# A change to a kernel

A Trainium2 kernel in Tile. Each change is traced through the code before it is run; then its result is given, and at the end why.

## The reference

~~~python
import numpy as np
import jax
import jax.numpy as jnp
def _softmax(x, axis=-1):
    return jax.nn.softmax(x, axis=axis)
def _gelu(x):
    return jax.nn.gelu(x, approximate=True)
def _silu(x):
    return jax.nn.silu(x)
def _sigmoid(x):
    return jax.nn.sigmoid(x)
def _layernorm(x, axis=-1, eps=1e-05):
    m = jnp.mean(x, axis=axis, keepdims=True)
    v = jnp.var(x, axis=axis, keepdims=True)
    return (x - m) / jnp.sqrt(v + eps)
def _scatter_add(tgt, idx, src, axis=0):
    return tgt.at[idx].add(src)
def _segment_sum(src, seg, n):
    return jax.ops.segment_sum(src, seg, n)
kernel_name = 'mk_adaln_ffn_d1_seqx_r4_f74301'
def setup_inputs(seed: int=0):
    np.random.seed(seed)
    _w = jnp.asarray
    def _rec_inputs():
        import jax
        import jax.numpy as jnp
        _rk = jax.random.key(seed)
        x = -1.394e-06 + 0.9999 * jax.random.normal(jax.random.fold_in(_rk, 1), (16, 256, 512), jnp.float32)
        _lenS = 256 - jax.random.randint(jax.random.fold_in(_rk, 7), (16,), 0, max(1, 256 // 4) + 1, jnp.int32)
        _lenS2 = 256 - jax.random.randint(jax.random.fold_in(_rk, 8), (16,), 0, max(1, 256 // 4) + 1, jnp.int32)
        cond_2048 = -0.00499425 + 1.0058 * jax.random.normal(jax.random.fold_in(_rk, 11), (16, 512), jnp.float32)
        return (x, cond_2048)
    x, cond_2048 = _rec_inputs()
    def _L0_cond_setup():
        import jax, jax.numpy as jnp
        import numpy as np
        B, T, D = (16, 128, 512)
        key = jax.random.key(seed)
        k0, k1, k2, k3 = jax.random.split(key, 4)
        scale = 1.0 / np.sqrt(D)
        return {'initial_state': jax.random.normal(k0, (B, D), jnp.float32), 'inputs': jax.random.normal(k1, (B, T, D), jnp.float32), 'W_ih': jax.random.normal(k2, (D, 3 * D), jnp.float32) * scale, 'W_hh': jax.random.normal(k3, (D, 3 * D), jnp.float32) * scale, 'b_ih': jnp.zeros((3 * D,), jnp.float32), 'b_hh': jnp.zeros((3 * D,), jnp.float32)}
    _L0_cond_all = _L0_cond_setup()
    _L0_cond_in = {k: v for k, v in _L0_cond_all.items() if k in ('W_ih', 'W_hh', 'b_ih', 'b_hh')}
    del _L0_cond_all
    def _L0_ffn_setup():
        import jax, jax.numpy as jnp
        import numpy as np
        IN_F, OUT_F = (512, 512)
        N_EXPERTS, RANK, TOP_K = (8, 128, 2)
        key = jax.random.key(seed)
        k_x, k_r, k_a, k_b = jax.random.split(key, 4)
        hidden_states = jax.random.normal(k_x, (4, 1024, IN_F), dtype=jnp.float32)
        router_w = jax.random.normal(k_r, (IN_F, N_EXPERTS), dtype=jnp.float32) * IN_F ** (-0.5)
        Wa = jax.random.normal(k_a, (N_EXPERTS, IN_F, RANK), dtype=jnp.float32) * IN_F ** (-0.5)
        Wb = jax.random.normal(k_b, (N_EXPERTS, RANK, OUT_F), dtype=jnp.float32) * RANK ** (-0.5)
        return {'hidden_states': hidden_states, 'router_w': router_w, 'Wa': Wa, 'Wb': Wb}
    _L0_ffn_all = _L0_ffn_setup()
    _L0_ffn_in = {k: v for k, v in _L0_ffn_all.items() if k in ('router_w', 'Wa', 'Wb')}
    del _L0_ffn_all
    return {'x': x, 'cond_2048': cond_2048, 'L0_cond_W_ih': _L0_cond_in['W_ih'], 'L0_cond_W_hh': _L0_cond_in['W_hh'], 'L0_cond_b_ih': _L0_cond_in['b_ih'], 'L0_cond_b_hh': _L0_cond_in['b_hh'], 'L0_ffn_router_w': _L0_ffn_in['router_w'], 'L0_ffn_Wa': _L0_ffn_in['Wa'], 'L0_ffn_Wb': _L0_ffn_in['Wb']}
def reference(x, cond_2048, L0_cond_W_ih, L0_cond_W_hh, L0_cond_b_ih, L0_cond_b_hh, L0_ffn_router_w, L0_ffn_Wa, L0_ffn_Wb):
    import jax
    import jax.numpy as jnp
    def _L0_cond_ref(initial_state, inputs, W_ih, W_hh, b_ih, b_hh):
        import jax, jax.numpy as jnp
        import numpy as np
        B, T, D = (16, 128, 512)
        def cell(h, x):
            gi = x @ W_ih + b_ih
            gh = h @ W_hh + b_hh
            i_r, i_z, i_n = jnp.split(gi, 3, axis=-1)
            h_r, h_z, h_n = jnp.split(gh, 3, axis=-1)
            r = jax.nn.sigmoid(i_r + h_r)
            z = jax.nn.sigmoid(i_z + h_z)
            n = jnp.tanh(i_n + r * h_n)
            h_new = (1.0 - z) * n + z * h
            return (h_new, h_new)
        xs = jnp.swapaxes(inputs, 0, 1)
        _, hs = jax.lax.scan(cell, initial_state, xs)
        return jnp.swapaxes(hs, 0, 1)
    def _L0_ffn_ref(hidden_states, router_w, Wa, Wb):
        import jax, jax.numpy as jnp
        import numpy as np
        IN_F, OUT_F = (512, 512)
        N_EXPERTS, RANK, TOP_K = (8, 128, 2)
        B, S, D = hidden_states.shape
        x = hidden_states.reshape(-1, D)
        norm = jnp.maximum(jnp.linalg.norm(x, axis=-1, keepdims=True), 1e-12)
        router_logits = x / norm @ router_w
        routing_weights = jax.nn.softmax(router_logits.astype(jnp.float32), axis=-1)
        rw, selected_experts = jax.lax.top_k(routing_weights, TOP_K)
        rw = rw / jnp.sum(rw, axis=-1, keepdims=True)
        rw = rw.astype(hidden_states.dtype)
        combine = jnp.sum(jax.nn.one_hot(selected_experts, N_EXPERTS, dtype=rw.dtype) * rw[..., None], axis=1)
        out = jnp.zeros((x.shape[0], OUT_F), dtype=hidden_states.dtype)
        for e in range(N_EXPERTS):
            out = out + combine[:, e, None] * (x @ Wa[e] @ Wb[e])
        return out.reshape(B, S, OUT_F)
    x = x + _L0_ffn_ref(_L0_cond_ref(cond_2048, x, L0_cond_W_ih, L0_cond_W_hh, L0_cond_b_ih, L0_cond_b_hh), L0_ffn_router_w, L0_ffn_Wa, L0_ffn_Wb)
    return x
_drawn_inputs = setup_inputs
def setup_inputs(seed=0):
    import zlib
    import numpy as np
    out = dict(_drawn_inputs(seed))
    spreads = {'L0_cond_b_ih': (0.0, 0.1), 'L0_cond_b_hh': (0.0, 0.1)}
    factors = {}
    for name, (base, spread) in spreads.items():
        noise = np.random.default_rng([zlib.crc32(name.encode()), seed]).standard_normal(out[name].shape)
        drawn = base * np.exp(spread * noise) if base else spread * noise
        out[name] = jnp.asarray(drawn.astype(out[name].dtype))
    for name, factor in factors.items():
        out[name] = (out[name] * factor).astype(out[name].dtype)
    return out
~~~

## The kernel

This version passes the check below.

~~~python
from contextlib import ExitStack
import concourse.bass as bass
import concourse.tile as tile
from concourse import mybir
from concourse.masks import make_identity
from concourse._compat import with_exitstack
FP = mybir.dt.float32
AF = mybir.ActivationFunctionType
ALU = mybir.AluOpType
AX = mybir.AxisListType
PSUM = bass.MemoryType.PSUM
P = 128
TS = 8
NG = 3
@with_exitstack
def gru_moe_kernel(
    ctx: ExitStack,
    tc: tile.TileContext,
    x: bass.AP,
    cond: bass.AP,
    w_ih: bass.AP,
    w_hh: bass.AP,
    b_ih: bass.AP,
    b_hh: bass.AP,
    router_w: bass.AP,
    wa: bass.AP,
    wb: bass.AP,
    out: bass.AP,
):
    nc = tc.nc
    B, T, D = x.shape
    E, _, R = wa.shape
    NJ = D // P
    NQ = P // 32
    NB = T // TS
    NM = TS // 2
    G = 3 * D
    HE = E // 2
    const = ctx.enter_context(tc.tile_pool(name="const", bufs=1))
    xp = ctx.enter_context(tc.tile_pool(name="xp", bufs=3))
    xtp = ctx.enter_context(tc.tile_pool(name="xtp", bufs=3))
    stp = ctx.enter_context(tc.tile_pool(name="stp", bufs=3))
    moe = ctx.enter_context(tc.tile_pool(name="moe", bufs=2))
    ps_g = ctx.enter_context(tc.tile_pool(name="ps_g", bufs=1, space=PSUM))
    ps_b = ctx.enter_context(tc.tile_pool(name="ps_b", bufs=4, space=PSUM))
    ps_r = ctx.enter_context(tc.tile_pool(name="ps_r", bufs=1, space=PSUM))
    def big(name):
        return ps_b.tile([P, 512], FP, tag="big", name=name)
    xs = {}
    def load_x(i):
        xt = xp.tile([P, NM, P], FP, tag="x", name=f"x_{i}")
        for j in range(NJ):
            for s in range(2):
                p0 = 32 * j + 16 * s
                nc.sync.dma_start(
                    xt[p0 : p0 + B],
                    x[:, i * TS + s : (i + 1) * TS : 2, j * P : (j + 1) * P],
                )
        xs[i] = xt
    load_x(0)
    h0 = const.tile([P, P], FP, name="h0")
    nc.vector.memset(h0, 0.0)
    for j in range(NJ):
        nc.scalar.dma_start(
            h0[32 * j + 16 : 32 * j + 32, :], cond[:, j * P : (j + 1) * P]
        )
    bias = const.tile([P, 4, P], FP, name="bias")
    bhh = const.tile([P, 2, P], FP, name="bhh")
    for j in range(NJ):
        q32 = slice(32 * j, 32 * j + 32)
        bi = b_ih.rearrange("(g j d) -> j g d", g=3, j=NJ)[j]
        bh = b_hh.rearrange("(g j d) -> j g d", g=3, j=NJ)[j]
        nc.scalar.dma_start(bias[q32, 1:4, :], bi[None].broadcast_to([32, 3, P]))
        nc.scalar.dma_start(bhh[q32], bh[None, 0:2].broadcast_to([32, 2, P]))
        nc.scalar.dma_start(bias[q32, 0:1, :], bh[None, 2:3].broadcast_to([32, 1, P]))
    nc.vector.tensor_add(bias[:, 1:3, :], bias[:, 1:3, :], bhh)
    wih = const.tile([P, NQ, G], FP, name="wih")
    for j in range(NJ):
        nc.sync.dma_start(
            wih[32 * j : 32 * j + 32, :, :],
            w_ih[j * P : (j + 1) * P, :].rearrange("(q c) n -> c q n", c=32),
        )
    whh = const.tile([P, NQ, G], FP, name="whh")
    for j in range(NJ):
        src = w_hh[j * P : (j + 1) * P, :].rearrange("(q c) n -> c q n", c=32)
        nc.sync.dma_start(whh[32 * j : 32 * j + 32, :, D:G], src[:, :, 0 : 2 * D])
        nc.sync.dma_start(whh[32 * j : 32 * j + 32, :, 0:D], src[:, :, 2 * D : G])
    load_x(1)
    wr_sb = const.tile([P, NQ, E], FP, name="wr_sb")
    wa_sb = const.tile([P, NQ, E, R], FP, name="wa_sb")
    for j in range(NJ):
        nc.sync.dma_start(
            wr_sb[32 * j : 32 * j + 32, :, :],
            router_w[j * P : (j + 1) * P, :].rearrange("(q c) e -> c q e", c=32),
        )
        for q in range(NQ):
            d0 = j * P + q * 32
            nc.sync.dma_start(
                wa_sb[32 * j : 32 * j + 32, q, :, :],
                wa[:, d0 : d0 + 32, :].rearrange("e c r -> c e r"),
            )
    wb_sb = const.tile([P, E, D], FP, name="wb_sb")
    nc.sync.dma_start(wb_sb, wb.rearrange("e r f -> r e f"))
    zero = const.tile([P, 512], FP, name="zero")
    nc.gpsimd.memset(zero, 0.0)
    ones = const.tile([P, 1], FP, name="ones")
    nc.gpsimd.memset(ones, 1.0)
    half = const.tile([P, 1], FP, name="half")
    nc.gpsimd.memset(half, 0.5)
    ident = const.tile([P, P], FP, name="ident")
    make_identity(nc, ident)
    hists = []
    for n in range(3):
        hist = const.tile([P, TS, NQ, 48], FP, name=f"hist_{n}")
        nc.gpsimd.memset(hist, 0.0)
        hists.append(hist)
    gates = []
    for n in range(NG):
        g = ps_g.tile([P, 512], FP, name=f"g_{n}")
        for j in range(NJ):
            nc.tensor.matmul(
                g[32 * j : 32 * j + 32, :], lhsT=zero[:, 0:32], rhs=zero,
                start=True, stop=True,
            )
        gates.append(g)
    xts = {}
    def seed(m):
        if m < T // 2:
            nc.scalar.copy(gates[m % NG], bias.rearrange("p g d -> p (g d)"))
    def trans_x(m):
        if m < T // 2:
            xt = xtp.tile([P, NQ, 32], FP, tag="xT", name=f"xT_{m}")
            nc.vector.transpose(
                xt.rearrange("p q c -> p (q c)"), xs[m // NM][:, m % NM, :]
            )
            xts[m] = xt
    def gate_in(m, q):
        for j in range(NJ):
            nc.tensor.matmul(
                gates[m % NG][32 * j : 32 * j + 32, P:512].rearrange(
                    "p (g d) -> p g d", g=3
                ),
                lhsT=xts[m][:, q, :],
                rhs=wih[:, q, :].rearrange("p (g j d) -> p g j d", g=3, j=NJ)[
                    :, :, j, :
                ],
                start=False,
                stop=(q == NQ - 1),
                skip_group_check=True,
            )
    class Moe:
        def __init__(self, i, hist):
            self.i, self.hist = i, hist
            self.ps = {}
        def prep(self):
            i = self.i
            hc = moe.tile([P, NQ, P], FP, tag="hc", name=f"hc_{i}")
            for q in range(NQ):
                nc.gpsimd.tensor_copy(
                    hc[:, q, :].rearrange("p (b t) -> p b t", t=TS),
                    self.hist[:, :, q, 16:32].rearrange("p t b -> p b t"),
                )
            sq = moe.tile([P, NQ, P], FP, tag="sq", name=f"sq_{i}")
            nc.gpsimd.tensor_mul(sq, hc, hc)
            self.hc, self.sq = hc, sq
            self.xr = moe.tile([P, D], FP, tag="xr", name=f"xr_{i}")
            nc.sync.dma_start(self.xr, x[:, i * TS : (i + 1) * TS, :])
        def route(self):
            i = self.i
            rt = ps_r.tile([P, 512], FP, tag="rt", name=f"rt_{i}")
            for q in range(NQ):
                nc.tensor.matmul(
                    rt[:, 0:E], lhsT=self.hc[:, q, :], rhs=wr_sb[:, q, :],
                    start=(q == 0), stop=(q == NQ - 1),
                )
            for q in range(NQ):
                nc.tensor.matmul(
                    rt[:, E : E + 1], lhsT=self.sq[:, q, :], rhs=ones,
                    start=(q == 0), stop=(q == NQ - 1),
                )
            self.rt = rt
        def soft1(self):
            i = self.i
            lg = moe.tile([P, E + 1], FP, tag="lg", name=f"lg_{i}")
            nc.vector.tensor_copy(lg, self.rt[:, 0 : E + 1])
            nrm = moe.tile([P, 1], FP, tag="nrm", name=f"nrm_{i}")
            nc.gpsimd.tensor_tensor(nrm, lg[:, E : E + 1], half, ALU.pow)
            self.lg, self.nrm = lg, nrm
        def soft2(self):
            i, lg = self.i, self.lg
            rn = moe.tile([P, 1], FP, tag="rn", name=f"rn_{i}")
            nc.vector.tensor_scalar_max(rn, self.nrm, 1e-12)
            nc.vector.reciprocal(rn, rn)
            ls = moe.tile([P, E], FP, tag="ls", name=f"ls_{i}")
            nc.vector.tensor_scalar_mul(ls, lg[:, 0:E], rn)
            mx = moe.tile([P, 1], FP, tag="mx", name=f"mx_{i}")
            nc.vector.reduce_max(mx, ls, axis=AX.X)
            nc.vector.tensor_scalar_mul(mx, mx, -1.0)
            ex = moe.tile([P, E], FP, tag="ex", name=f"ex_{i}")
            sm = moe.tile([P, 1], FP, tag="sm", name=f"sm_{i}")
            nc.scalar.activation(ex, ls, AF.Exp, bias=mx, accum_out=sm)
            self.ex, self.sm = ex, sm
        def soft3(self):
            i = self.i
            pr = moe.tile([P, 14], FP, tag="pr", name=f"pr_{i}")
            nc.gpsimd.memset(pr[:, E:14], 2.0)
            rs = moe.tile([P, 1], FP, tag="rs", name=f"rs_{i}")
            nc.vector.reciprocal(rs, self.sm)
            nc.vector.tensor_scalar_mul(pr[:, 0:E], self.ex, rs)
            m8 = moe.tile([P, 8], FP, tag="m8", name=f"m8_{i}")
            nc.vector.max(m8, pr)
            rp = moe.tile([P, 14], FP, tag="rp", name=f"rp_{i}")
            nc.vector.match_replace(rp, m8, pr, 0.0)
            s2 = moe.tile([P, 1], FP, tag="s2", name=f"s2_{i}")
            nc.vector.tensor_add(s2, m8[:, 6:7], m8[:, 7:8])
            nc.vector.reciprocal(s2, s2)
            cb = moe.tile([P, E], FP, tag="cb", name=f"cb_{i}")
            nc.vector.tensor_sub(cb, pr[:, 0:E], rp[:, 0:E])
            nc.vector.tensor_scalar_mul(cb, cb, s2)
            self.cb = cb
            self.a = moe.tile([P, E, R], FP, tag="a", name=f"a_{i}")
            self.aT = moe.tile([P, E, P], FP, tag="aT", name=f"aT_{i}")
        def down(self, s, q):
            if q == 0:
                self.ps["a", s] = big(f"a_ps_{self.i}_{s}")
            for c in range(NJ):
                c32 = slice(32 * c, 32 * c + 32)
                nc.tensor.matmul(
                    self.ps["a", s][c32, :],
                    lhsT=self.hc[:, q, c32],
                    rhs=wa_sb[:, q, s * HE : (s + 1) * HE, :].rearrange(
                        "p e r -> p (e r)"
                    ),
                    start=(q == 0),
                    stop=(q == NQ - 1),
                )
        def scale(self, s):
            e4 = slice(s * HE, (s + 1) * HE)
            nc.vector.tensor_mul(
                self.a[:, e4, :],
                self.ps.pop(("a", s)).rearrange("p (e r) -> p e r", e=HE),
                self.cb[:, e4, None].broadcast_to([P, HE, R]),
            )
        def trans(self, s):
            ps = big(f"aT_ps_{self.i}_{s}")
            for k in range(HE):
                nc.tensor.transpose(
                    ps[:, k * P : (k + 1) * P], self.a[:, s * HE + k, :], ident
                )
            self.ps["t", s] = ps
        def evict(self, s):
            nc.scalar.copy(
                self.aT[:, s * HE : (s + 1) * HE, :].rearrange("p e t -> p (e t)"),
                self.ps.pop(("t", s)),
            )
        def up(self, e):
            if e == 0:
                self.ps["o"] = big(f"o_ps_{self.i}")
            for c in range(NJ):
                c32 = slice(32 * c, 32 * c + 32)
                nc.tensor.matmul(
                    self.ps["o"][c32, :],
                    lhsT=self.aT[:, e, c32],
                    rhs=wb_sb[:, e, :],
                    start=(e == 0),
                    stop=(e == E - 1),
                )
        def store(self):
            i = self.i
            o = moe.tile([P, D], FP, tag="o", name=f"o_{i}")
            nc.vector.tensor_add(o, self.ps.pop("o"), self.xr)
            nc.sync.dma_start(out[:, i * TS : (i + 1) * TS, :], o)
        PE = [
            [],
            [("route",)],
            [("down", 0, 0), ("down", 0, 1)],
            [("down", 0, 2), ("down", 0, 3)],
            [("down", 1, 0), ("down", 1, 1)],
            [("down", 1, 2), ("down", 1, 3), ("trans", 0)],
            [("trans", 1), ("up", 0), ("up", 1)],
            [("up", 2), ("up", 3)],
            [("up", 4), ("up", 5)],
            [("up", 6), ("up", 7)],
        ]
        AFTER = [
            [("prep",)],
            [("soft1",)],
            [("soft2",)],
            [("soft3",)],
            [("scale", 0)],
            [("evict", 0), ("scale", 1)],
            [("evict", 1)],
            [],
            [],
            [("store",)],
        ]
    def h_in(hist, t):
        return hist[:, t, :, 0:32] if t % 2 == 0 else hist[:, t, :, 16:48]
    def step(i, t, hT, hrow):
        g = gates[(i * NM + t // 2) % NG]
        for q in range(NQ):
            for j in range(NJ):
                nc.tensor.matmul(
                    g[32 * j : 32 * j + 32, 0 : 3 * P].rearrange(
                        "p (g d) -> p g d", g=3
                    ),
                    lhsT=hT[:, q, :],
                    rhs=whh[:, q, :].rearrange("p (g j d) -> p g j d", g=3, j=NJ)[
                        :, :, j, :
                    ],
                    start=False,
                    stop=(q == NQ - 1),
                    skip_group_check=True,
                )
        rz = stp.tile([P, 2 * P], FP, tag="rz", name=f"rz_{i}_{t}")
        nc.scalar.activation(rz, g[:, P : 3 * P], AF.Tanh, scale=0.5)
        n = stp.tile([P, P], FP, tag="n", name=f"n_{i}_{t}")
        nc.vector.scalar_tensor_tensor(
            n, rz[:, 0:P], 1.0, g[:, 0:P], ALU.add, ALU.mult
        )
        nc.vector.scalar_tensor_tensor(
            n, n, 0.5, g[:, 3 * P : 4 * P], ALU.mult, ALU.add
        )
        nc.scalar.activation(n, n, AF.Tanh)
        zh = stp.tile([P, P], FP, tag="zh", name=f"zh_{i}_{t}")
        nc.vector.scalar_tensor_tensor(
            zh, rz[:, P : 2 * P], 1.0, hrow, ALU.add, ALU.mult
        )
        zc = stp.tile([P, P], FP, tag="zc", name=f"zc_{i}_{t}")
        nc.vector.tensor_scalar(zc, rz[:, P : 2 * P], -0.5, 0.5, ALU.mult, ALU.add)
        nc.vector.tensor_mul(n, n, zc)
        hn = stp.tile([P, P], FP, tag="hn", name=f"hn_{i}_{t}")
        nc.vector.scalar_tensor_tensor(hn, zh, 0.5, n, ALU.mult, ALU.add)
        hist = hists[i % 3]
        lo = 16 if t % 2 == 0 else 0
        nc.vector.transpose(
            hist[:, t, :, lo : lo + 32], hn.rearrange("p (q c) -> p q c", q=NQ)
        )
        return h_in(hist, t)
    def back(hT, name):
        hrow = stp.tile([P, P], FP, tag="h", name=name)
        nc.vector.transpose(hrow.rearrange("p (q c) -> p q c", q=NQ), hT)
        return hrow
    h0T = const.tile([P, NQ, 48], FP, name="h0T")
    nc.gpsimd.memset(h0T, 0.0)
    nc.vector.transpose(h0T[:, :, 0:32], h0.rearrange("p (q c) -> p q c", q=NQ))
    hT = h0T[:, :, 16:48]
    hrow = back(hT, "h_first")
    seed(0)
    seed(1)
    trans_x(0)
    trans_x(1)
    for q in range(NQ):
        gate_in(0, q)
    blocks = []
    for i in range(NB):
        if i + 2 < NB:
            load_x(i + 2)
        for t in range(TS):
            m = i * NM + t // 2
            hT = step(i, t, hT, hrow)
            if m + 1 < T // 2:
                for q in (0, 1) if t % 2 == 0 else (2, 3):
                    gate_in(m + 1, q)
            for b in blocks:
                b.age += 1
                for what, *args in b.PE[b.age]:
                    getattr(b, what)(*args)
            hrow = back(hT, f"h_{i}_{t}")
            for b in blocks:
                for what, *args in b.AFTER[b.age]:
                    getattr(b, what)(*args)
            blocks = [b for b in blocks if b.age + 1 < len(b.PE)]
            if t % 2 == 0:
                trans_x(m + 2)
            else:
                seed(m + 2)
        b = Moe(i, hists[i % 3])
        b.age = -1
        blocks.append(b)
    while blocks:
        for b in blocks:
            b.age += 1
            for what, *args in b.PE[b.age] + b.AFTER[b.age]:
                getattr(b, what)(*args)
        blocks = [b for b in blocks if b.age + 1 < len(b.PE)]
_INS = [
    "x",
    "cond_2048",
    "L0_cond_W_ih",
    "L0_cond_W_hh",
    "L0_cond_b_ih",
    "L0_cond_b_hh",
    "L0_ffn_router_w",
    "L0_ffn_Wa",
    "L0_ffn_Wb",
]
_OUTS = [((16, 256, 512), "float32")]
def kernel(**inputs):
    import numpy as _np
    import concourse.bacc as _bacc
    import concourse.tile as _tile
    from concourse import mybir as _mybir
    from concourse.bass_utils import run_bass_kernel_spmd as _run
    nc = _bacc.Bacc("TRN2", target_bir_lowering=False, num_devices=1)
    arrays, args = {}, []
    for name in _INS:
        a = _np.ascontiguousarray(inputs[name])
        arrays[f"in_{name}_dram"] = a
        args.append(
            nc.dram_tensor(
                f"in_{name}_dram", a.shape, _mybir.dt.from_np(a.dtype), kind="ExternalInput"
            ).ap()
        )
    for i, (shape, dtype) in enumerate(_OUTS):
        dt = _mybir.dt.from_np(_np.dtype(dtype))
        args.append(nc.dram_tensor(f"out_{i}_dram", shape, dt, kind="ExternalOutput").ap())
    with _tile.TileContext(nc) as tc:
        gru_moe_kernel(tc, *args)
    r = _run(nc, [arrays], core_ids=[0])
    got = tuple(r.results[0][f"out_{i}_dram"] for i in range(len(_OUTS)))
    return got[0]
~~~

## The check

Each version is built for the chip and then run in the instruction-level simulator with its race detector on. The run must end, and the outputs must be finite and agree with the reference within bounds. A version can fail by a data race, a semaphore race, a deadlock, NaN or inf, wrong values, a read of memory that it has not written, or a refusal by the build. The simulator fills memory that was never written with NaN and refuses most reads of bytes that still belong to an earlier tile. Tile gives a tile its slot at its first write; tiles of one tag take their slots in the order in which the code first writes them, while other ready work may be reordered; a deadlock over slots is found when the kernel is built. The race detector takes semaphore waits and drains, with what follows from them, as order. Queue order serves between TensorE's matmuls and transposes, except in the row-tile case below; on another engine it does not order a compute instruction's write after an earlier compute instruction's read, whatever the distance. It also counts as data races, when nothing orders them, two engines on one PSUM bank and 32-partition quadrant, reads included; two matmuls from different row tiles of one tiling mode into one bank and quadrant; and two Pool instructions in which different Q7 cores both read or both write the same 16 partitions, the cores being counted from each operand's start partition. A wait on an engine's compute instruction covers its earlier compute instructions. Most reads of SBUF or PSUM bytes last written under another tensor's name are refused, padding included.

## Change 1, to the kernel above

~~~diff
--- before.py
+++ after.py
@@ -2,9 +2,10 @@
 import concourse.bass as bass
 import concourse.tile as tile
 from concourse import mybir
-from concourse.masks import make_identity
+from concourse.masks import make_identity, make_upper_triangular
 from concourse._compat import with_exitstack
 FP = mybir.dt.float32
+I32 = mybir.dt.int32
 AF = mybir.ActivationFunctionType
 ALU = mybir.AluOpType
 AX = mybir.AxisListType
@@ -12,6 +13,8 @@
 P = 128
 TS = 8
 NG = 3
+CHUNKS = [6, 9, 7, 4, 2]
+LAG = 11
 @with_exitstack
 def gru_moe_kernel(
     ctx: ExitStack,
@@ -40,6 +43,15 @@
     xp = ctx.enter_context(tc.tile_pool(name="xp", bufs=3))
     xtp = ctx.enter_context(tc.tile_pool(name="xtp", bufs=3))
     stp = ctx.enter_context(tc.tile_pool(name="stp", bufs=3))
+    rwp = ctx.enter_context(tc.tile_pool(name="rwp", bufs=2))
+    chk = ctx.enter_context(tc.tile_pool(name="chk", bufs=2))
+    slb = ctx.enter_context(tc.tile_pool(name="slb", bufs=3))
+    dram = ctx.enter_context(
+        tc.tile_pool(name="dram", bufs=2, space=bass.MemoryType.DRAM)
+    )
+    dramc = ctx.enter_context(
+        tc.tile_pool(name="dramc", bufs=1, space=bass.MemoryType.DRAM)
+    )
     moe = ctx.enter_context(tc.tile_pool(name="moe", bufs=2))
     ps_g = ctx.enter_context(tc.tile_pool(name="ps_g", bufs=1, space=PSUM))
     ps_b = ctx.enter_context(tc.tile_pool(name="ps_b", bufs=4, space=PSUM))
@@ -101,6 +113,13 @@
             )
     wb_sb = const.tile([P, E, D], FP, name="wb_sb")
     nc.sync.dma_start(wb_sb, wb.rearrange("e r f -> r e f"))
+    wa_rows = dramc.tile([E * P, NQ * R], FP, name="wa_rows")
+    for e in range(E):
+        nc.sync.dma_start(
+            wa_rows[e * P : (e + 1) * P, :].rearrange("p (q r) -> p q r", q=NQ),
+            wa_sb[:, :, e, :],
+        )
+    wb_rows = wb.rearrange("e r f -> (e r) f")
     zero = const.tile([P, 512], FP, name="zero")
     nc.gpsimd.memset(zero, 0.0)
     ones = const.tile([P, 1], FP, name="ones")
@@ -109,6 +128,34 @@
     nc.gpsimd.memset(half, 0.5)
     ident = const.tile([P, P], FP, name="ident")
     make_identity(nc, ident)
+    upper = const.tile([P, P], FP, name="upper")
+    make_upper_triangular(nc, upper, val=1.0, diag=False)
+    ones_sq = const.tile([P, P], FP, name="ones_sq")
+    nc.gpsimd.memset(ones_sq, 1.0)
+    KM = max(CHUNKS)
+    SM = max((2 * P * k + (P - 1) * E) // P for k in CHUNKS)
+    pages = const.tile([P, KM], FP, name="pages")
+    for k in range(KM):
+        nc.gpsimd.memset(pages[:, k : k + 1], float(P * k))
+    count = const.tile([P, SM], FP, name="count")
+    for k in range(SM):
+        nc.gpsimd.memset(count[:, k : k + 1], float(k))
+    before = const.tile([P, E, E], FP, name="before")
+    nc.gpsimd.memset(before, 0.0)
+    for e in range(1, E):
+        nc.gpsimd.memset(before[:, e, 0:e], 1.0)
+    x_slots = []
+    for n in range(2):
+        xd = dramc.tile([SM * P, D], FP, name=f"x_slots_{n}")
+        nc.sync.dma_start(
+            xd.rearrange("(p k) f -> p k f", p=P),
+            zero[:, None, :].broadcast_to([P, SM, D]),
+        )
+        x_slots.append(xd)
+    pidx_i = const.tile([P, 1], I32, name="pidx_i")
+    nc.gpsimd.iota(pidx_i, pattern=[[0, 1]], base=0, channel_multiplier=1)
+    pidx = const.tile([P, 1], FP, name="pidx")
+    nc.gpsimd.tensor_copy(pidx, pidx_i)
     hists = []
     for n in range(3):
         hist = const.tile([P, TS, NQ, 48], FP, name=f"hist_{n}")
@@ -148,6 +195,323 @@
                 stop=(q == NQ - 1),
                 skip_group_check=True,
             )
+    def softmax(i, lg, nrm):
+        rn = moe.tile([P, 1], FP, tag="rn", name=f"rn_{i}")
+        nc.vector.tensor_scalar_max(rn, nrm, 1e-12)
+        nc.vector.reciprocal(rn, rn)
+        ls = moe.tile([P, E], FP, tag="ls", name=f"ls_{i}")
+        nc.vector.tensor_scalar_mul(ls, lg[:, 0:E], rn)
+        mx = moe.tile([P, 1], FP, tag="mx", name=f"mx_{i}")
+        nc.vector.reduce_max(mx, ls, axis=AX.X)
+        nc.vector.tensor_scalar_mul(mx, mx, -1.0)
+        ex = moe.tile([P, E], FP, tag="ex", name=f"ex_{i}")
+        sm = moe.tile([P, 1], FP, tag="sm", name=f"sm_{i}")
+        nc.scalar.activation(ex, ls, AF.Exp, bias=mx, accum_out=sm)
+        return ex, sm
+    def top2(i, ex, sm, mask, cb):
+        pr = moe.tile([P, 14], FP, tag="pr", name=f"pr_{i}")
+        nc.gpsimd.memset(pr[:, E:14], 2.0)
+        rs = moe.tile([P, 1], FP, tag="rs", name=f"rs_{i}")
+        nc.vector.reciprocal(rs, sm)
+        nc.vector.tensor_scalar_mul(pr[:, 0:E], ex, rs)
+        m8 = moe.tile([P, 8], FP, tag="m8", name=f"m8_{i}")
+        nc.vector.max(m8, pr)
+        rp = moe.tile([P, 14], FP, tag="rp", name=f"rp_{i}")
+        nc.vector.match_replace(rp, m8, pr, -1.0)
+        s2 = moe.tile([P, 1], FP, tag="s2", name=f"s2_{i}")
+        nc.vector.tensor_add(s2, m8[:, 6:7], m8[:, 7:8])
+        nc.vector.reciprocal(s2, s2)
+        nc.vector.tensor_scalar(mask, rp[:, 0:E], 0.0, None, ALU.is_lt)
+        nc.vector.scalar_tensor_tensor(cb, pr[:, 0:E], s2, mask, ALU.mult, ALU.mult)
+    class Chunk:
+        def __init__(self, c, k):
+            self.c, self.k = c, k
+            self.n_slabs = (2 * P * k + (P - 1) * E) // P
+            self.mask = chk.tile([P, KM + 1, E], FP, tag="mask", name=f"mask_{c}")
+            self.pre = chk.tile([P, KM + 1, E], FP, tag="pre", name=f"pre_{c}")
+            self.cb = chk.tile([P, KM, E], FP, tag="cb", name=f"cb_{c}")
+            nc.gpsimd.memset(self.pre[:, 0, :], 0.0)
+            nc.gpsimd.memset(self.mask[:, k, :], 0.0)
+            self.x = x_slots[c % 2]
+            self.y = dramc.tile([self.n_slabs * P, D], FP, name=f"y_slots_{c}")
+            self.rows = []
+        def ranks(self):
+            c, k = self.c, self.k
+            ps = ps_r.tile([P, 512], FP, tag="rt", name=f"rank_{c}")
+            n = k * E
+            nc.tensor.matmul(
+                ps[:, 0 : n + E], lhsT=ones_sq,
+                rhs=self.pre[:, 0 : k + 1, :].rearrange("p k e -> p (k e)"),
+                start=True, stop=False,
+            )
+            nc.tensor.matmul(
+                ps[:, 0 : n + E], lhsT=upper,
+                rhs=self.mask[:, 0 : k + 1, :].rearrange("p k e -> p (k e)"),
+                start=False, stop=True,
+            )
+            self.rank = chk.tile([P, KM + 1, E], FP, tag="rank", name=f"rk_{c}")
+            nc.vector.tensor_copy(
+                self.rank[:, 0 : k + 1, :].rearrange("p k e -> p (k e)"),
+                ps[:, 0 : n + E],
+            )
+        def places(self):
+            c, k, S = self.c, self.k, self.n_slabs
+            full = chk.tile([P, E, KM], FP, tag="full", name=f"full_{c}")
+            nc.vector.tensor_tensor(
+                full[:, :, 0:k],
+                self.rank[:, k, :, None].broadcast_to([P, E, k]),
+                pages[:, None, 0:k].broadcast_to([P, E, k]),
+                ALU.is_gt,
+            )
+            t8 = chk.tile([P, E], FP, tag="t8", name=f"t8_{c}")
+            nc.vector.reduce_sum(t8, full[:, :, 0:k], axis=AX.X)
+            tri = chk.tile([P, E, E], FP, tag="tri", name=f"tri_{c}")
+            nc.vector.tensor_tensor(
+                tri, before, t8[:, None, :].broadcast_to([P, E, E]), ALU.mult
+            )
+            first = chk.tile([P, E], FP, tag="first", name=f"first_{c}")
+            nc.vector.reduce_sum(first, tri, axis=AX.X)
+            slot = chk.tile([P, KM, E], FP, tag="slot", name=f"slot_{c}")
+            sv = slot[:, 0:k, :]
+            nc.vector.scalar_tensor_tensor(
+                sv, first[:, None, :].broadcast_to([P, k, E]), float(P),
+                self.rank[:, 0:k, :], ALU.mult, ALU.add,
+            )
+            nc.vector.scalar_tensor_tensor(
+                sv, sv, 1.0, self.mask[:, 0:k, :], ALU.add, ALU.mult
+            )
+            self.hi = chk.tile([P, KM], FP, tag="hi", name=f"hi_{c}")
+            nc.vector.reduce_max(self.hi[:, 0:k], sv, axis=AX.X)
+            lo = chk.tile([P, KM], FP, tag="lo", name=f"lo_{c}")
+            nc.vector.reduce_sum(lo[:, 0:k], sv, axis=AX.X)
+            nc.vector.tensor_sub(lo[:, 0:k], lo[:, 0:k], self.hi[:, 0:k])
+            self.idx = []
+            for v, what in ((self.hi, "ihi"), (lo, "ilo")):
+                ix = chk.tile([P, KM], I32, tag=what, name=f"{what}_{c}")
+                nc.vector.tensor_scalar(
+                    ix[:, 0:k], v[:, 0:k], -1.0, 0.0, ALU.add, ALU.max
+                )
+                self.idx.append(ix)
+            self.t8, self.first, self.sv = t8, first, sv
+        def experts(self):
+            c, k, S = self.c, self.k, self.n_slabs
+            end = chk.tile([P, E], FP, tag="end", name=f"end_{c}")
+            nc.vector.tensor_add(end, self.first, self.t8)
+            past = chk.tile([P, SM, E - 1], FP, tag="past", name=f"past_{c}")
+            nc.vector.tensor_tensor(
+                past[:, 0:S, :],
+                end[:, None, 0 : E - 1].broadcast_to([P, S, E - 1]),
+                count[:, 0:S, None].broadcast_to([P, S, E - 1]),
+                ALU.is_le,
+            )
+            ef = chk.tile([P, SM], FP, tag="ef", name=f"ef_{c}")
+            nc.vector.reduce_sum(ef[:, 0:S], past[:, 0:S, :], axis=AX.X)
+            self.wrow = chk.tile([P, SM], I32, tag="wrow", name=f"wrow_{c}")
+            nc.vector.tensor_scalar(
+                self.wrow[:, 0:S], ef[:, 0:S], float(P), pidx, ALU.mult, ALU.add
+            )
+            eq = chk.tile([P, KM, E], FP, tag="eq", name=f"eq_{c}")
+            nc.vector.tensor_tensor(
+                eq[:, 0:k, :], self.sv,
+                self.hi[:, 0:k, None].broadcast_to([P, k, E]), ALU.is_equal,
+            )
+            nc.vector.tensor_mul(eq[:, 0:k, :], eq[:, 0:k, :], self.cb[:, 0:k, :])
+            whi = chk.tile([P, KM], FP, tag="whi", name=f"whi_{c}")
+            nc.vector.reduce_sum(whi[:, 0:k], eq[:, 0:k, :], axis=AX.X)
+            wlo = chk.tile([P, KM], FP, tag="wlo", name=f"wlo_{c}")
+            nc.vector.reduce_sum(wlo[:, 0:k], self.cb[:, 0:k, :], axis=AX.X)
+            nc.vector.tensor_sub(wlo[:, 0:k], wlo[:, 0:k], whi[:, 0:k])
+            self.w = [whi, wlo]
+        def fetch(self, k):
+            ht = moe.tile([P, D], FP, tag="ht2", bufs=2, name=f"ht2_{self.c}_{k}")
+            nc.sync.dma_start(ht, self.rows[k].rearrange("b t d -> (b t) d"))
+            self.ht = getattr(self, "ht", {})
+            self.ht[k] = ht
+        def scatter(self, k):
+            for ix in self.idx:
+                ins = nc.gpsimd.indirect_dma_start(
+                    out=self.x[:, :],
+                    out_offset=bass.IndirectOffsetOnAxis(ap=ix[:, k : k + 1], axis=0),
+                    in_=self.ht[k][:, :],
+                    in_offset=None,
+                    bounds_check=SM * P - 1,
+                    oob_is_err=False,
+                ).ins
+                key = f"scatter_{self.c}"
+                if self.started:
+                    tc.declare_no_dep(ins, group=key, reason="different slots")
+                tc.add_to_no_dep_group(key, ins)
+                self.started = True
+        started = False
+        def tables(self):
+            k = self.k
+            PE = [[] for _ in range(6)] + [[("ranks",)]]
+            AFTER = [[] for _ in range(7)]
+            AFTER[6] = [("places",), ("fetch", 0), ("fetch", 1)]
+            AFTER.append([("experts",)] + [("scatter", 0), ("scatter", 1)])
+            for n in range(2, k, 2):
+                AFTER[-1] += [("fetch", m) for m in (n, n + 1) if m < k]
+                AFTER.append([("scatter", m) for m in (n, n + 1) if m < k])
+            PE += [[] for _ in range(len(AFTER) - len(PE))]
+            self.PE, self.AFTER = PE, AFTER
+    class Route:
+        def __init__(self, i, hist, rows, chunk, k):
+            self.i, self.hist, self.rows = i, hist, rows
+            self.chunk, self.k = chunk, k
+        def keep(self):
+            hd = dram.tile([B, TS, D], FP, tag="H", bufs=14, name=f"H_{self.i}")
+            for j in range(NJ):
+                for s in range(2):
+                    p0 = 32 * j + 16 * s
+                    nc.sync.dma_start(
+                        hd[:, s:TS:2, j * P : (j + 1) * P],
+                        self.rows[p0 : p0 + B, s:TS:2, :],
+                    )
+            self.chunk.rows.append(hd)
+        def fetch(self):
+            self.ht = moe.tile([P, D], FP, tag="ht", name=f"ht_{self.i}")
+            nc.sync.dma_start(
+                self.ht, self.chunk.rows[self.k].rearrange("b t d -> (b t) d")
+            )
+        def logits(self):
+            rt = ps_r.tile([P, 512], FP, tag="rt", name=f"rt_{self.i}")
+            for q in range(NQ):
+                nc.tensor.matmul(
+                    rt[:, 0:E],
+                    lhsT=self.hc[:, q, :], rhs=wr_sb[:, q, :],
+                    start=(q == 0), stop=(q == NQ - 1),
+                )
+            self.rt = rt
+        def gather(self):
+            self.hc = moe.tile([P, NQ, P], FP, tag="hc", name=f"hc_{self.i}")
+            for q in range(NQ):
+                nc.gpsimd.tensor_copy(
+                    self.hc[:, q, :].rearrange("p (b t) -> p b t", t=TS),
+                    self.hist[:, :, q, 16:32].rearrange("p t b -> p b t"),
+                )
+        def soft0(self):
+            self.lg = moe.tile([P, E], FP, tag="lgs", name=f"lg_{self.i}")
+            nc.vector.tensor_copy(self.lg, self.rt[:, 0:E])
+        def norm(self):
+            i = self.i
+            junk = moe.tile([P, D], FP, tag="junk", bufs=1, name=f"junk_{i}")
+            ss = moe.tile([P, 1], FP, tag="ss", name=f"ss_{i}")
+            nc.scalar.activation(junk, self.ht, AF.Square, accum_out=ss)
+            self.nrm = moe.tile([P, 1], FP, tag="nrm", name=f"nrm_{i}")
+            nc.gpsimd.tensor_tensor(self.nrm, ss, half, ALU.pow)
+        def soft1(self):
+            self.ex, self.sm = softmax(self.i, self.lg, self.nrm)
+        def soft2(self):
+            ch, k = self.chunk, self.k
+            top2(self.i, self.ex, self.sm, ch.mask[:, k, :], ch.cb[:, k, :])
+            nc.gpsimd.tensor_add(ch.pre[:, k + 1, :], ch.pre[:, k, :], ch.mask[:, k, :])
+        PE = [[], [("logits",)], [], [], [], []]
+        AFTER = [
+            [("keep",), ("gather",)],
+            [("fetch",), ("soft0",)],
+            [],
+            [("norm",)],
+            [("soft1",)],
+            [("soft2",)],
+        ]
+    class Slab:
+        def __init__(self, chunk, n):
+            self.chunk, self.n = chunk, n
+            self.name = f"{chunk.c}_{n}"
+        def load(self):
+            n, ch = self.n, self.chunk
+            self.xg = slb.tile([P, P // 32, P], FP, tag="xg", name=f"xg_{self.name}")
+            for j in range(NJ):
+                nc.sync.dma_start(
+                    self.xg[32 * j : 32 * j + 32],
+                    ch.x[n * P : (n + 1) * P, j * P : (j + 1) * P].rearrange(
+                        "(g s) d -> s g d", s=32
+                    ),
+                )
+            self.wa = slb.tile([P, NQ, R], FP, tag="wag", name=f"wag_{self.name}")
+            self.wb = slb.tile([P, D], FP, tag="wbg", name=f"wbg_{self.name}")
+            for dst, src in (
+                (self.wa.rearrange("p q r -> p (q r)"), wa_rows[:, :]),
+                (self.wb[:, :], wb_rows),
+            ):
+                nc.gpsimd.indirect_dma_start(
+                    out=dst,
+                    out_offset=None,
+                    in_=src,
+                    in_offset=bass.IndirectOffsetOnAxis(
+                        ap=ch.wrow[:, n : n + 1], axis=0
+                    ),
+                    bounds_check=E * P - 1,
+                    oob_is_err=False,
+                )
+        def turn(self):
+            self.xt = slb.tile([P, NQ, P], FP, tag="xgT", bufs=2, name=f"xgT_{self.name}")
+            nc.vector.transpose(
+                self.xt.rearrange("p q (g s) -> p g q s", s=32),
+                self.xg.rearrange("p g (q c) -> p g q c", c=32),
+            )
+        def down(self):
+            ps = big(f"at_ps_{self.name}")
+            for q in range(NQ):
+                for c in range(NJ):
+                    c32 = slice(32 * c, 32 * c + 32)
+                    nc.tensor.matmul(
+                        ps[c32, 0:P], lhsT=self.wa[:, q, c32], rhs=self.xt[:, q, :],
+                        start=(q == 0), stop=(q == NQ - 1),
+                    )
+            self.ps = ps
+        def mid(self):
+            self.at = slb.tile([P, P], FP, tag="at", bufs=2, name=f"at_{self.name}")
+            nc.scalar.copy(self.at, self.ps[:, 0:P])
+        def up(self):
+            ps = big(f"y_ps_{self.name}")
+            for c in range(NJ):
+                c32 = slice(32 * c, 32 * c + 32)
+                nc.tensor.matmul(
+                    ps[c32, :], lhsT=self.at[:, c32], rhs=self.wb,
+                    start=True, stop=True,
+                )
+            self.ps = ps
+        def store(self):
+            n = self.n
+            y = slb.tile([P, D], FP, tag="y", bufs=2, name=f"y_{self.name}")
+            nc.scalar.copy(y, self.ps)
+            nc.sync.dma_start(self.chunk.y[n * P : (n + 1) * P, :], y)
+        PE = [[], [], [], [("down",)], [("up",)]]
+        AFTER = [[("load",)], [], [("turn",)], [("mid",)], [("store",)]]
+    class Combine:
+        def __init__(self, i, chunk, k):
+            self.i, self.chunk, self.k = i, chunk, k
+        def load(self):
+            i, ch = self.i, self.chunk
+            self.xr = moe.tile([P, D], FP, tag="xr", name=f"xr_{i}")
+            nc.sync.dma_start(self.xr, x[:, i * TS : (i + 1) * TS, :])
+            self.y = []
+            for n, ix in enumerate(ch.idx):
+                y = slb.tile([P, D], FP, tag=f"yg{n}", bufs=2, name=f"yg_{i}_{n}")
+                nc.gpsimd.indirect_dma_start(
+                    out=y[:, :],
+                    out_offset=None,
+                    in_=ch.y[:, :],
+                    in_offset=bass.IndirectOffsetOnAxis(
+                        ap=ix[:, self.k : self.k + 1], axis=0
+                    ),
+                    bounds_check=ch.n_slabs * P - 1,
+                    oob_is_err=False,
+                )
+                self.y.append(y)
+        def add(self, n):
+            i, k = self.i, self.k
+            if n == 0:
+                self.o = moe.tile([P, D], FP, tag="o", name=f"o_{i}")
+            nc.vector.scalar_tensor_tensor(
+                self.o, self.y[n], self.chunk.w[n][:, k : k + 1],
+                self.o if n else self.xr, ALU.mult, ALU.add,
+            )
+            if n:
+                nc.sync.dma_start(out[:, i * TS : (i + 1) * TS, :], self.o)
+        PE = [[], [], [], []]
+        AFTER = [[("load",)], [], [("add", 0)], [("add", 1)]]
     class Moe:
         def __init__(self, i, hist):
             self.i, self.hist = i, hist
@@ -160,7 +524,7 @@
                     hc[:, q, :].rearrange("p (b t) -> p b t", t=TS),
                     self.hist[:, :, q, 16:32].rearrange("p t b -> p b t"),
                 )
-            sq = moe.tile([P, NQ, P], FP, tag="sq", name=f"sq_{i}")
+            sq = moe.tile([P, NQ, P], FP, tag="sq", bufs=1, name=f"sq_{i}")
             nc.gpsimd.tensor_mul(sq, hc, hc)
             self.hc, self.sq = hc, sq
             self.xr = moe.tile([P, D], FP, tag="xr", name=f"xr_{i}")
@@ -187,39 +551,14 @@
             nc.gpsimd.tensor_tensor(nrm, lg[:, E : E + 1], half, ALU.pow)
             self.lg, self.nrm = lg, nrm
         def soft2(self):
-            i, lg = self.i, self.lg
-            rn = moe.tile([P, 1], FP, tag="rn", name=f"rn_{i}")
-            nc.vector.tensor_scalar_max(rn, self.nrm, 1e-12)
-            nc.vector.reciprocal(rn, rn)
-            ls = moe.tile([P, E], FP, tag="ls", name=f"ls_{i}")
-            nc.vector.tensor_scalar_mul(ls, lg[:, 0:E], rn)
-            mx = moe.tile([P, 1], FP, tag="mx", name=f"mx_{i}")
-            nc.vector.reduce_max(mx, ls, axis=AX.X)
-            nc.vector.tensor_scalar_mul(mx, mx, -1.0)
-            ex = moe.tile([P, E], FP, tag="ex", name=f"ex_{i}")
-            sm = moe.tile([P, 1], FP, tag="sm", name=f"sm_{i}")
-            nc.scalar.activation(ex, ls, AF.Exp, bias=mx, accum_out=sm)
-            self.ex, self.sm = ex, sm
+            self.ex, self.sm = softmax(self.i, self.lg, self.nrm)
         def soft3(self):
             i = self.i
-            pr = moe.tile([P, 14], FP, tag="pr", name=f"pr_{i}")
-            nc.gpsimd.memset(pr[:, E:14], 2.0)
-            rs = moe.tile([P, 1], FP, tag="rs", name=f"rs_{i}")
-            nc.vector.reciprocal(rs, self.sm)
-            nc.vector.tensor_scalar_mul(pr[:, 0:E], self.ex, rs)
-            m8 = moe.tile([P, 8], FP, tag="m8", name=f"m8_{i}")
-            nc.vector.max(m8, pr)
-            rp = moe.tile([P, 14], FP, tag="rp", name=f"rp_{i}")
-            nc.vector.match_replace(rp, m8, pr, 0.0)
-            s2 = moe.tile([P, 1], FP, tag="s2", name=f"s2_{i}")
-            nc.vector.tensor_add(s2, m8[:, 6:7], m8[:, 7:8])
-            nc.vector.reciprocal(s2, s2)
-            cb = moe.tile([P, E], FP, tag="cb", name=f"cb_{i}")
-            nc.vector.tensor_sub(cb, pr[:, 0:E], rp[:, 0:E])
-            nc.vector.tensor_scalar_mul(cb, cb, s2)
-            self.cb = cb
-            self.a = moe.tile([P, E, R], FP, tag="a", name=f"a_{i}")
-            self.aT = moe.tile([P, E, P], FP, tag="aT", name=f"aT_{i}")
+            mask = moe.tile([P, E], FP, tag="mask", name=f"mask_b{i}")
+            self.cb = moe.tile([P, E], FP, tag="cb", name=f"cb_b{i}")
+            top2(i, self.ex, self.sm, mask, self.cb)
+            self.a = moe.tile([P, E, R], FP, tag="a", bufs=1, name=f"a_{i}")
+            self.aT = moe.tile([P, E, P], FP, tag="aT", bufs=1, name=f"aT_{i}")
         def down(self, s, q):
             if q == 0:
                 self.ps["a", s] = big(f"a_ps_{self.i}_{s}")
@@ -296,7 +635,7 @@
         ]
     def h_in(hist, t):
         return hist[:, t, :, 0:32] if t % 2 == 0 else hist[:, t, :, 16:48]
-    def step(i, t, hT, hrow):
+    def step(i, t, hT, hrow, rows):
         g = gates[(i * NM + t // 2) % NG]
         for q in range(NQ):
             for j in range(NJ):
@@ -329,7 +668,7 @@
         zc = stp.tile([P, P], FP, tag="zc", name=f"zc_{i}_{t}")
         nc.vector.tensor_scalar(zc, rz[:, P : 2 * P], -0.5, 0.5, ALU.mult, ALU.add)
         nc.vector.tensor_mul(n, n, zc)
-        hn = stp.tile([P, P], FP, tag="hn", name=f"hn_{i}_{t}")
+        hn = rows[:, t, :]
         nc.vector.scalar_tensor_tensor(hn, zh, 0.5, n, ALU.mult, ALU.add)
         hist = hists[i % 3]
         lo = 16 if t % 2 == 0 else 0
@@ -352,38 +691,78 @@
     trans_x(1)
     for q in range(NQ):
         gate_in(0, q)
-    blocks = []
+    agents = []
+    starts = {}
+    end = 0
+    ends = []
+    for k in CHUNKS:
+        end += k * TS
+        ends.append(end)
+    ready = [e + LAG for e in ends]
+    until = ready[1:] + [ready[-1] + TS * CHUNKS[-1]]
+    slabs = [(2 * P * k + (P - 1) * E) // P for k in CHUNKS]
+    def at_step(n, make):
+        starts.setdefault(n, []).append(make)
+    chunks = []
+    for c, k in enumerate(CHUNKS):
+        at_step(ends[c] - k * TS, lambda c=c, k=k: chunks.append(Chunk(c, k)))
+        for n in range(slabs[c]):
+            at_step(
+                ready[c] + n * (until[c] - ready[c]) // slabs[c],
+                lambda c=c, n=n: agents.append(Slab(chunks[c], n)),
+            )
+        for n in range(k):
+            at_step(
+                until[c] + len(Slab.PE) + n,
+                lambda c=c, k=k, n=n: agents.append(
+                    Combine(ends[c] // TS - k + n, chunks[c], n)
+                ),
+            )
+    def advance(phase):
+        for g in agents:
+            if phase == 0:
+                g.age = getattr(g, "age", -1) + 1
+            for what, *args in (g.PE, g.AFTER)[phase][g.age]:
+                getattr(g, what)(*args)
+        if phase == 1:
+            agents[:] = [g for g in agents if g.age + 1 < len(g.PE)]
+    n_sparse = sum(CHUNKS)
+    now = 0
     for i in range(NB):
         if i + 2 < NB:
             load_x(i + 2)
+        rows = rwp.tile([P, TS, P], FP, tag="rows", name=f"rows_{i}")
         for t in range(TS):
+            for make in starts.pop(now, []):
+                make()
+            now += 1
             m = i * NM + t // 2
-            hT = step(i, t, hT, hrow)
+            hT = step(i, t, hT, hrow, rows)
             if m + 1 < T // 2:
                 for q in (0, 1) if t % 2 == 0 else (2, 3):
                     gate_in(m + 1, q)
-            for b in blocks:
-                b.age += 1
-                for what, *args in b.PE[b.age]:
-                    getattr(b, what)(*args)
+            advance(0)
             hrow = back(hT, f"h_{i}_{t}")
-            for b in blocks:
-                for what, *args in b.AFTER[b.age]:
-                    getattr(b, what)(*args)
-            blocks = [b for b in blocks if b.age + 1 < len(b.PE)]
+            advance(1)
             if t % 2 == 0:
                 trans_x(m + 2)
             else:
                 seed(m + 2)
-        b = Moe(i, hists[i % 3])
-        b.age = -1
-        blocks.append(b)
-    while blocks:
-        for b in blocks:
-            b.age += 1
-            for what, *args in b.PE[b.age] + b.AFTER[b.age]:
-                getattr(b, what)(*args)
-        blocks = [b for b in blocks if b.age + 1 < len(b.PE)]
+        if i < n_sparse:
+            ch = chunks[-1]
+            k = i - (ends[ch.c] // TS - ch.k)
+            agents.append(Route(i, hists[i % 3], rows, ch, k))
+            if k == ch.k - 1:
+                ch.tables()
+                agents.append(ch)
+        else:
+            agents.append(Moe(i, hists[i % 3]))
+    while agents or starts:
+        for make in starts.pop(now, []):
+            make()
+        now += 1
+        advance(0)
+        advance(1)
 _INS = [
     "x",
     "cond_2048",
~~~

### Trace

1. Hunks in order.
   - Imports, `I32`, `CHUNKS = [6, 9, 7, 4, 2]`, `LAG = 11`.
   - Pools `rwp`, `chk`, `slb`, and DRAM pools `dram`, `dramc`.
   - `wa_rows` in DRAM.
   - Constants `upper`, `ones_sq`, `pages`, `count`, `before`, `pidx`, and two zeroed `x_slots`.
   - `softmax`, `top2`, and classes `Chunk`, `Route`, `Slab`, `Combine`.
   - `Moe`: `sq`, `a`, `aT` go to bufs=1, and the shared helpers are used.
   - `step` writes `hn` into `rows[:, t, :]`.
   - The main loop becomes `agents` and `starts`.

2. Timetable.
   - `ends` = 48, 120, 176, 208, 224; `ready` = 59, 131, 187, 219, 235; `until` = 131, 187, 219, 235, 251.
   - Slabs are 2k+7: 19, 25, 21, 15, 11, so SM=25 and KM=9.
   - Combines begin at 136, 192, 224, 240, 256. Blocks 28 to 31 stay dense.
   - For k=9 the chunk is age 7 at step 127 (scatters 0 and 1) and age 11 at 131 (scatter 8). Slab 0 loads at 131 and sits later in `agents`, so it is traced after the last scatter.
   - Last route: `soft2` at `ends+5`, `ranks` at `ends+6`. Order holds.

3. Index arithmetic.
   - `m8` holds six 2.0 values, then the top two. `match_replace` marks exactly those with -1.0, so `mask` has two ones per token.
   - `ranks` gives earlier blocks' totals plus lower partitions. Entry k gives the grand total, because `mask[:, k, :]` is memset to 0.
   - Pages per expert are ceil(total/128), at most k; their sum is at most floor(2k + 7.94) = 2k+7.
   - `sv` carries slot+1, so `hi` and `lo` are distinct and nonzero. Indices are unique and in bounds.
   - `wrow` is 128·expert + p, with expert at most 7. It matches the rows of both `wa_rows` and `wb_rows`.

4. Layout.
   - An even t holds valid h at rows 32j..32j+15 and an odd t at 32j+16 and up. `keep` uses `p0 = 32 * j + 16 * s` with `s:TS:2`, which agrees.
   - `hc` orders tokens (b t), and so does `rows[k].rearrange("b t d -> (b t) d")`.
   - `turn` gives xt[32j+c, q, 32g+s] = xg[32j+s, g, 32q+c], matching `wa`'s (j c) partitions. `down` yields [r, slot] and `up` yields [slot, f]. Values agree with the reference.

5. Unwritten bytes?
   - `x_slots` are zero-filled before any scatter, so an unused slot holds zeros or older finite rows.
   - All `n_slabs` rows of `y` are stored by `until+3`; the first combine is at `until+5`.
   - `pre`, `mask` and `rank` are read only through 0:k+1, all written. The `zero` memset precedes the fill DMA. Closed.

6. Scatters without mutual dependence.
   - `tc.declare_no_dep(ins, group=key, ...)` removes only edges inside one chunk's group. Step 3 shows the rows differ.
   - The first scatter carries no declaration and takes its waits on the fill and on earlier slab loads.
   - Chunk 4 scatters from 231, and chunk 2's last slab load is issued at 217. Whether a slab load waits on every group member rests on builder bookkeeping that is not printed. DMAs have no order without a semaphore, as the Trainium skill says in "DMA: Bandwidth & Descriptors", so this remains the riskiest access.

7. SBUF bytes per partition, padded to 32.
   - const: 108992. xp 6144, xtp 1536, stp 9216, rwp 8192.
   - chk: 3808·2 = 7616.
   - slb: xg, wag, wbg 18432; xgT 4096; at 1024; y, yg0, yg1 12288; sum 35840.
   - moe: hc 4096, sq 2048, xr 4096, a and aT 8192, o 4096, ht and ht2 8192, junk 2048, small tiles about 1216; sum 33984.
   - Total: 211520. The Trainium skill's "SBUF — State Buffer" gives about 208 KiB usable, 212992. It fits by roughly 1.4 KiB.

8. PSUM.
   - Three gates, one `rt`, four `big` make eight banks.
   - At most one slab starts per step, so a step holds one `at_ps` and one `y_ps`. A dense block adds two at most: at age 4 `a_ps` 0 and 1, at age 5 `a_ps_1` and `aT_ps_0`, at age 6 `aT_ps_1` and `o_ps`. The sum is four, enough.
   - `rt` writers fall on steps 1 and 6 modulo 8, each evicted in its step.
   - Column tiles go to separate quadrants, so `start` in one does not clear another.

9. Slot cycle on `xr` (bufs=2)?
   - At 240, Moe 28 and 29 hold both. Combine 0's load waits for Moe 28's `store` add at 241, which needs nothing behind that load.
   - Combine 1 waits for Combine 0's `add(0)`; Combine 2 waits for Combine 1's. Combine 1's `o` slot comes from Moe 28's out DMA, queued earlier on sync. No cycle.

10. Slot cycle on `ihi`, `ilo`, `whi`, `wlo` (bufs=2)?
   - Chunk 4's `places` at 230 wants chunk 2's `ihi` slot, but Combine 6 of chunk 2 loads at 230, later in `agents`. That gather wants Combine 4's `yg0`, released by its `add(0)`, a VectorE operation also later in code.
   - The edges run Combine 4 `add(0)` → Combine 6 gather → chunk 4 `ihi` → scatter. `ilo` and `add(1)` behave alike, and `whi` waits for Combine 6's `add(0)` at 232.
   - None of these adds needs chunk 4's results, and the first-write order within each tag is kept. Ready VectorE work may pass the blocked write, so the graph is acyclic.

11. `wbg` (bufs=3).
   - With a slab each step, slab n+3's gather waits for `up(n)` one step later. That `up` needs `mid` and the recurrence, neither behind the gather. A Route gather or norm of the same step precedes it in `agents`.
   - `rows` (2) waits on the `keep` DMAs of sparse blocks.

12. Engine legality. PSUM is read by VectorE and ScalarE only. Pool operands are SBUF, starting at partition 0, so each core keeps its own partitions. Casts to I32 are exact below 2^24. The four-dimensional `transpose` view has three free dimensions.

13. Forecast: a pass is the likelier result. The riskiest access is the group of undeclared-order scatters read by `Slab.load`; the disjoint slots of step 3 and the undeclared first scatter close their mutual order, with the reader side left to the builder. The reordering of step 10 and the thin margin of step 7 come next.

Verdict before the run: it passes the check (chance of passing: 66 in 100).

### Result

The version passed the check.

## Why change 1 passed

A near version produced NaN or inf:

~~~text
NonfiniteError: X_0_308 has 9856 nan elements, 60.15625%
~~~

From that version to this one:

~~~diff
--- before.py
+++ after.py
@@ -145,4 +145,12 @@
     for e in range(1, E):
         nc.gpsimd.memset(before[:, e, 0:e], 1.0)
+    x_slots = []
+    for n in range(2):
+        xd = dramc.tile([SM * P, D], FP, name=f"x_slots_{n}")
+        nc.sync.dma_start(
+            xd.rearrange("(p k) f -> p k f", p=P),
+            zero[:, None, :].broadcast_to([P, SM, D]),
+        )
+        x_slots.append(xd)
     pidx_i = const.tile([P, 1], I32, name="pidx_i")
     nc.gpsimd.iota(pidx_i, pattern=[[0, 1]], base=0, channel_multiplier=1)
@@ -225,6 +233,6 @@
             nc.gpsimd.memset(self.pre[:, 0, :], 0.0)
             nc.gpsimd.memset(self.mask[:, k, :], 0.0)
-            self.x = dram.tile([SM * P, D], FP, tag="X", name=f"X_{c}")
-            self.y = dram.tile([SM * P, D], FP, tag="Y", name=f"Y_{c}")
+            self.x = x_slots[c % 2]
+            self.y = dramc.tile([self.n_slabs * P, D], FP, name=f"y_slots_{c}")
             self.rows = []
         def ranks(self):
@@ -489,5 +497,5 @@
                         ap=ix[:, self.k : self.k + 1], axis=0
                     ),
-                    bounds_check=SM * P - 1,
+                    bounds_check=ch.n_slabs * P - 1,
                     oob_is_err=False,
                 )
~~~

A chunk of k blocks scatters 2·128·k rows, while `n_slabs` covers 2k+7 pages, because each expert's rows are rounded up to whole pages. The last page of an expert therefore usually has slots that no scatter writes, yet `Slab.load` reads all 128 rows.

What keeps this right is the fill `zero[:, None, :].broadcast_to([P, SM, D])` into both `x_slots`, together with `self.x = x_slots[c % 2]`. The fill writes all SM·128 rows once. Later chunks reuse the same two tensors, so an unused slot holds zeros or an older finite row under the same name.

The near version made a fresh `dram.tile(..., tag="X", name=f"X_{c}")` for each chunk, with no fill. Its message names X_0. 60.15625% of 16384 elements is 9856, and 9856/128 = 77, which fits one 128 by 128 piece of a slab load with 77 empty rows and 51 scattered ones. Which page it was is not printed.

The deciding rule comes from the check and its message: memory never written holds NaN, and that NaN is reported. By the code, a bad slot would stay in its own `y` row, which no `ix` selects. The near version's effect on a chip is not run.

The trace in hindsight. Step 5 decided it: "`x_slots` are zero-filled before any scatter, so an unused slot holds zeros or older finite rows", which is exactly what the near version lacked. Recounted: step 3's 2k+7 pages; step 7's 211520 bytes against about 208 KiB, leaving about 1,300; step 2's combine starts of 136, 192, 224, 240 and 256.

Step 6 left the scatter-to-`Slab.load` order to unprinted builder bookkeeping, and steps 9 and 10 relied on how slots are freed and work reordered. The pass settles these for the build and the race detector only; order on a chip is not run.

To carry over. When rows are scattered into page-rounded slots and whole pages are read back, compare rows scattered with rows read, and find the line that writes the remainder under the same tensor name before the first read.
